# A change to a kernel

A Trainium2 kernel in raw Bass. Each change is traced through the code before it is run; then its result is given, and at the end why.

## The inputs

From the reference program:

~~~python
kernel_name = 'mk_xattn_ffn_d1_seqx_r4_b6be1d'
~~~

The reference program's inputs, by name, type and shape:

~~~text
x: float32 [8, 512, 256]
ctx_1024: float32 [8, 64, 256]
L0_xattn_Wq: float32 [256, 16, 64]
L0_xattn_bq: float32 [16, 64]
L0_xattn_Wk: float32 [256, 16, 64]
L0_xattn_bk: float32 [16, 64]
L0_xattn_Wv: float32 [256, 16, 64]
L0_xattn_bv: float32 [16, 64]
L0_xattn_Wo: float32 [16, 64, 256]
L0_xattn_bo: float32 [256]
L0_ffn_wq: float32 [256, 256]
L0_ffn_wk: float32 [256, 256]
L0_ffn_wv: float32 [256, 256]
L0_ffn_wo: float32 [256, 256]
L0_ffn_w1: float32 [256, 1024]
L0_ffn_w2: float32 [1024, 256]
L0_ffn_w3: float32 [256, 1024]
L0_ffn_attn_norm_w: float32 [256]
L0_ffn_ff_norm_w: float32 [256]
L0_ffn_moe_norm_w: float32 [256]
L0_ffn_router_w: float32 [256, 8]
L0_ffn_ew1: float32 [8, 256, 256]
L0_ffn_ew2: float32 [8, 256, 256]
L0_ffn_ew3: float32 [8, 256, 256]
~~~

## The kernel

This version passes the check below. Parts that the changes do not touch are left out, as marked.

~~~python
from contextlib import ExitStack
import concourse.bass as bass
from concourse import mybir
ALU = mybir.AluOpType
ACT = mybir.ActivationFunctionType
AX = mybir.AxisListType
F32 = mybir.dt.float32
F32R = mybir.dt.float32r
BF16 = mybir.dt.bfloat16
P = 128
B, S, D = 8, 512, 256
T = S // P
KD = D // P
CH, CHD, CK = 16, 64, 64
PAIRS = CH // 2
H, HD = 16, 16
NREP = 6
KREP = NREP * HD
MROWS = 3
G = H // 4
FF = 1024
FB = FF // P
E, EH = 8, 256
EB = EH // P
EPS = 1e-5
REG = S * B + P
MT = 2 * S * B // P + E
EW = (2 * KD + EB) * D
MASKED = -1e30
PBUF = 4
EW_EARLY = 4
Q_PART = (0, 0, 1, 1, 0, 2)
K_PART = (0, 1, 0, 1, 2, 0)
PER = dict(
# ... lines 35 to 37 left out
    pT_ps=8, pT_sb=8, pv_ps=4, xb=1, x1=4, mv2=4, rstd2=4, xn2=4, xT2=2, xn2T=2,
    qk_ps=4, part1=4, rest1=4, part2=4, part3=4, v_ps=4, v_sb=4, lg=4,
    q_out=96, k_out=96, rep_q=96, rep_k=96,
    gmax=1, gexp=1, mask=1, rank_ps=1, slot=1, slot_copy=1, scat=256, dve_step=36, pool_a=5,
    a_ps=44, a_max=44, m_part=3, mT_ps=3, mT_sb=3, m_row=144,
    b_ps=20, b_exp=20, av_ps=4, av_sb=4, avT_ps=4, o_rec=4, o_nrm=4,
    oT_ps=2, oT_sb=2, wo_ps=2, wo_sq=2, wo_ri=1, wo_n=2, h=1, yb=1, hT_ps=2, hT_sb=2, hT_lo=2,
    fu_ps=8, fu_th=8, fu_u=8, fu_g=8, fd_ps=8, fd_sq=1, fd_ri=1, fd_n=1, y=1, y_out=16, pool_f=2,
)
AHEAD = dict(fd_n=1, fd_ps=1, y=1, y_out=16)
def maxima(hp):
    return [("max", hp, t) for t in range(T)]
STEPS = [
# ... lines 51 to 72 left out
def steps_of(attention, net):
    if attention:
        return [s for s in STEPS if net or s[0][0] != "f"]
    return [("f_out_t", G - 1), ("f_o_turn",), ("f_wo",), ("f_o_norm",), ("f_h_turn",)]
def ending():
    order = []
    for m in range(FB + 1):
        if m < FB:
            order += [("fu", m)]
        if m >= 1:
            order += [("fd", m - 1), ("gate", m - 1), ("mix", m - 1), ("mix_sq", m - 1)]
        if m >= 2:
            order += [("mix_y", m - 2)]
    order += [("mix_y", B - 1)]
    return order + [("f_end",), ("f_scale",)]
EARLY = 5 * T
SHIFTS = ((0, 8), (8, 12), (12, 16))
def rep_at(h):
    return h % (H // KD) * KD + h // (H // KD)
def up_banks(b, m):
    return (0, 1) if b is None and m % 2 else (4, 5)
def score_segments(j):
    order = (0, 1, 3, 2) if j % 2 == 0 else (2, 0, 1, 3)
    at = j * 1280
    found = []
    for kb in order:
        n = S - kb * P
        found.append((kb, at, n))
        at += n
    return found
def xattn_ffn(nc, A, out):
    per = PER
    counted = {}
    with ExitStack() as ctx:
        def sb(name, shape, dt=F32):
            return ctx.enter_context(nc.sbuf_tensor(name, shape, dt))
        def sem(name):
            return ctx.enter_context(nc.semaphore(name))
        reps_free = sem("reps_free")
        sems = {n: sem(n) for n in per}
        kv_out = [sem(f"p0_kv_out{i}") for i in range(4)]
        p0 = {n: sem("p0_" + n) for n in ("w_first", "bias_ps", "w_early", "w_mid", "w_late", "norms", "split_hi", "split", "ident", "const", "iota", "tr_ps", "tr_sb", "kv_ps", "kv_sb", "bk")}
        moe = {n: sem("moe_" + n) for n in ("table_step", "table", "ids_off", "ids", "ew_in", "zero", "xs_free", "xT_ps", "xT", "up_ps", "th", "u", "g", "gT_ps", "gT", "dn_ps", "eo")}
        xs_in = [sem(f"xs_in{i}") for i in range(4)]
        ids_in = [sem(f"ids_in{i}") for i in range(4)]
        eo_out = [sem(f"eo_out{i}") for i in range(4)]
        fin = {n: sem("fin_" + n) for n in ("gated", "mix", "sq", "eps", "ri", "scaled", "y", "y_in", "out")}
        got = [sem(f"got{i}") for i in range(PBUF)]
# ... lines 121 to 149 left out
        pad_ids = sb("pad_ids", [P, E + 1], mybir.dt.uint32)
        ids_all = sb("ids_all", [P, 2 * B * T], mybir.dt.uint32)
        zeros = sb("zeros", [P, D])
# ... lines 153 to 156 left out
        def part(a, n):
            return room[:, a:a + n]
# ... lines 159 to 174 left out
        bias_in = part(14336 + 3 * 512, P)[0:3 * PAIRS, :]
        kv_st = part(14336, 2048).rearrange("p (i n) -> p i n", i=4)
        ew = part(0, E * EW)
        base2 = E * EW
        xs = part(base2, 4 * D).rearrange("p (i n) -> p i n", i=4)
        xsT = part(base2 + 1024, 2 * D).rearrange("p (i n) -> p i n", i=2)
        e_th = part(base2 + 1536, 2 * D).rearrange("p (i n) -> p i n", i=2)
        e_uu = part(base2 + 2048, 2 * D).rearrange("p (i n) -> p i n", i=2)
        e_g = part(base2 + 2560, 2 * D).rearrange("p (i n) -> p i n", i=2)
        e_gT = part(base2 + 3072, 2 * D).rearrange("p (i n) -> p i n", i=2)
        eo = part(base2 + 3584, 4 * D).rearrange("p (i n) -> p i n", i=4)
        xin = sb("xin", [P, T, D])
        x1 = sb("x1", [P, T, D])
        xn = sb("xn", [P, T, D])
        yb = sb("yb", [P, T, D])
        xnT = sb("xnT", [P, KD, S])
        xn2T = sb("xn2T", [P, KD, S])
# ... lines 192 to 219 left out
        lg, g_a, g_b, g_c, mask1, mask2, mask, pos = (small[:, i, :, :] for i in range(8))
        g1 = sb("g1", [P, 8, T])
        maskb = sb("maskb", [P, T, E], BF16)
        ahead = sb("ahead", [P, T + 1, E])
        idx_f = sb("idx_f", [P, T, 2])
        idx_u = sb("idx_u", [P, T * 2], mybir.dt.uint32)
        ids_now = sb("ids_now", [P, T * 2], mybir.dt.uint32)
        ids_in_sb = sb("ids_in_sb", [P, 4], mybir.dt.uint32)
        ids_off = sb("ids_off", [P, 4], mybir.dt.uint32)
        ids_u = sb("ids_u", [P, 4], mybir.dt.uint32)
        spare_off = sb("spare_off", [P, MT], mybir.dt.uint32)
# ... lines 231 to 243 left out
        table = sb("table", [P, 2, MT], mybir.dt.uint32)
# ... lines 245 to 247 left out
        pair = part(0, PBUF * 2 * T * D).rearrange("p (i t k d) -> p i t k d", i=PBUF, t=T, k=2)
        mixed = part(8192, PBUF * T * D).rearrange("p (i t d) -> p i t d", i=PBUF, t=T)
        squares_e = part(12288, PBUF * T * D).rearrange("p (i t d) -> p i t d", i=PBUF, t=T)
        y_home = [part(16896 + i * T * D, T * D).rearrange("p (t d) -> p t d", t=T) for i in range(B - 1)]
        ss_e = sb("ss_e", [P, PBUF, T])
        se_e = sb("se_e", [P, PBUF, T])
        ri_e = sb("ri_e", [P, PBUF, T])
        ps = ctx.enter_context(nc.psum_tensor("ps", [P, 8 * 512], F32))
        def bank(i, n=512, at=0):
            return ps[:, i * 512 + at:i * 512 + at + n]
        def internal(name, shape, dt=F32):
            return nc.dram_tensor(name, shape, dt, kind="Internal").ap()
        kt_d = internal("kt_d", (PAIRS, P, B * CK))
        vt_d = internal("vt_d", (PAIRS, P, B * CK))
        parts_d = internal("parts_d", (3, 2, P, KD, S), BF16)
        y_d = internal("y_d", (B, P, T, D))
        xs_d = internal("xs_d", (E * REG + P, D))
        ids_d = internal("ids_d", (E * REG + P, 1), mybir.dt.uint32)
        pair_d = internal("pair_d", (2 * B * S + (E + 1 + MT) * P, D))
        def done(ins, name, n=1):
            counted[name] = counted.get(name, 0) + n
            return ins.then_inc(sems[name], n)
        def need(eng, b, name, k):
            eng.wait_ge(sems[name], b * per[name] + k + AHEAD.get(name, 0))
        def before(eng, b, name):
            if not (isinstance(b, int) and b == 0):
                eng.wait_ge(sems[name], b * per[name] + AHEAD.get(name, 0))
        def carry_wait():
            nc.vector.memset(spare[:, :], 0.0)
        def in_batches(eng, walk, before_last=lambda: None):
            walk(0, None)
            for b in range(1, B):
                walk(b, b - 1)
            before_last()
            walk(None, B - 1)
        def walked(b, c, end=False):
            return ending() if end else steps_of(b is not None, c is not None)
        def in_tiles(eng, walk, peeled=1):
            for q in range(peeled):
                walk(q, q == 0, False)
            with eng.Fori(peeled, MT // 4 - 1, 1) as q:
                walk(q, False, False)
            walk(MT // 4 - 1, False, True)
        x_v = A["x"].rearrange("b (t p) d -> b p t d", p=P)
        o_v = out.rearrange("b (t p) d -> b p t d", p=P)
        def at_batch(v, b):
            return v[b:b + 1, :, :, :].rearrange("a p t d -> p (a t) d") if isinstance(b, int) else v[bass.ds(b, 1), :, :, :].rearrange("a p t d -> p (a t) d")
        def span(b, n):
            return slice(b * n, (b + 1) * n) if isinstance(b, int) else bass.ds(b * n, n)
        block = ctx.enter_context(nc.Block())
        @block.sync
        def _(sp):
            def load_x(b):
                before(sp, b, "xb")
                before(sp, b, "xn1")
                done(sp.dma_start(xin[:, :, :], at_batch(x_v, b)), "x_in", 16)
# ... lines 304 to 306 left out
            for dst, src, name in ((wq_c, "L0_xattn_Wq", "w_first"), (wk_c, "L0_xattn_Wk", "w_early"), (wv_c, "L0_xattn_Wv", "w_early")):
                for k in range(KD):
                    sp.dma_start(dst[:, k, :], A[src].rearrange("m h d -> m (h d)")[k * P:(k + 1) * P, :]).then_inc(p0[name], 16)
            sp.dma_start(wo_c[:, :, :], A["L0_xattn_Wo"].rearrange("h d m -> (h d) m").rearrange("(a p) m -> p a m", p=P)).then_inc(p0["w_mid"], 16)
            sp.dma_start(bo_bc[:, :], A["L0_xattn_bo"].partition_broadcast(P)).then_inc(p0["w_mid"], 16)
# ... lines 312 to 318 left out
            def load_late_weights():
                for dst, src in ((wq, "L0_ffn_wq"), (wk, "L0_ffn_wk")):
                    sp.dma_start(dst[:, :, :], A[src].rearrange("(k p) n -> p k n", p=P)).then_inc(p0["w_late"], 16)
                sp.dma_start(wv[:, :, 0:D], A["L0_ffn_wv"].rearrange("(k p) n -> p k n", p=P)).then_inc(p0["w_late"], 16)
                sp.dma_start(wv[:, :, D:D + E], A["L0_ffn_router_w"].rearrange("(k p) n -> p k n", p=P)).then_inc(p0["w_late"], 16)
                for dst, src in ((wo, "L0_ffn_wo"), (w13_in[0], "L0_ffn_w1"), (w13_in[1], "L0_ffn_w3"), (w2, "L0_ffn_w2")):
                    sp.dma_start(dst[:, :, :], A[src].rearrange("(k p) n -> p k n", p=P)).then_inc(p0["w_late"], 16)
                for dst, src in ((aw_bc, "L0_ffn_attn_norm_w"), (fw_bc, "L0_ffn_ff_norm_w"), (mw_bc, "L0_ffn_moe_norm_w")):
                    sp.dma_start(dst[:, :], A[src].partition_broadcast(P)).then_inc(p0["w_late"], 16)
            def batch(b, c, end=False):
                if b is not None:
                    if c is not None:
                        before(sp, b, "rep_k")
                        sp.sem_inc(reps_free, 1)
                    before(sp, b, "vw_ps")
                    for dst, src in ((k_bd, kt_d), (v_bd, vt_d)):
                        for i in range(2):
                            half = slice(i * CHD, (i + 1) * CHD)
                            done(sp.dma_start(dst[half, :, i * CK:(i + 1) * CK],
                                              src.rearrange("a p n -> p a n")[half, :, span(b, CK)]), "kv_in", 16)
                    if c is not None:
                        load_x(b)
                    else:
                        load_late_weights()
                    for a in range(4):
                        for i, name in enumerate(("part1", "part2", "part3")):
                            need(sp, b, name, a + 1)
                            done(sp.dma_start(parts_d[i, a // 2, :, a % 2, :], parts[i][:, a, :]), ("q_out", "k_out")[a // 2], 16)
                    if c is not None:
                        before(sp, b, "b_ps")
                        sp.sem_inc(reps_free, 1)
                    if c is None:
                        sp.wait_ge(p0["split"], 2)
                    need(sp, b, "k_out", per["k_out"])
                    for j in range(NREP):
                        src = parts_d[K_PART[j], 1, :, :, :].rearrange("(h d) a n -> d h (a n)", d=HD)
                        done(sp.dma_start(k_rep[j:KREP:NREP, :, :].rearrange("d (h a) n -> d h (a n)", a=KD), src), "rep_k", 16)
                    for i, (first_head, end_head) in enumerate(SHIFTS):
                        need(sp, b, "mT_sb", i + 1)
                        if i == 1 and b == B - 1:
                            need(sp, b, "pv_ps", per["pv_ps"])
                            load_experts(range(EW_EARLY))
                        for r in range(MROWS):
                            done(sp.dma_start(q_rep[KREP + r:KREP + r + 1, rep_at(first_head):rep_at(end_head - 1) + 1:KD, :], mT[r * H + first_head:r * H + end_head, i, :]), "m_row", 16)
                if b is not None and c is not None:
                    need(sp, c, "y", 1)
                    done(sp.dma_start(at_batch(y_d, c), yb[:, :, :]), "y_out", 16)
            def tiles(q, is_first, is_last):
                for i in range(4):
                    row = sp.value_load(table[0:1, 1, span(q * 4 + i, 1)], min_val=0, max_val=E * REG)
                    if not is_first:
                        sp.wait_ge(moe["xT_ps"], q * 4 + i - 3)
                        sp.sem_inc(moe["xs_free"], 1)
                    sp.dma_start(xs[:, i, :], xs_d[bass.ds(row, P), :]).then_inc(xs_in[i], 16)
            def load_experts(experts):
                for e in experts:
                    up = ew[:, e * EW:e * EW + 2 * KD * D].rearrange("p (k i n) -> p k i n", k=KD, i=2)
                    down = ew[:, e * EW + 2 * KD * D:(e + 1) * EW].rearrange("p (m n) -> p m n", m=EB)
                    for dst, w in ((up[:, :, 0, :], "L0_ffn_ew1"), (up[:, :, 1, :], "L0_ffn_ew3"), (down, "L0_ffn_ew2")):
                        sp.dma_start(dst, A[w][e, :, :].rearrange("(k p) n -> p k n", p=P)).then_inc(moe["ew_in"], 16)
            def experts_first():
                sp.wait_ge(sems["av_ps"], B * per["av_ps"])
                sp.wait_ge(sems["b_ps"], B * per["b_ps"])
                load_experts(range(EW_EARLY, E))
                sp.wait_ge(moe["table"], 2)
                for e in range(E):
                    row = sp.value_load(zero_row[0:1, e:e + 1], min_val=0, max_val=E * REG - P)
                    sp.dma_start(xs_d[bass.ds(row, P), :], zeros[:, :]).then_inc(moe["zero"], 16)
                    sp.dma_start(ids_d[bass.ds(row, P), :], pad_ids[:, e:e + 1]).then_inc(moe["zero"], 16)
                sp.dma_start(xs_d[E * REG:, :], zeros[:, :]).then_inc(moe["zero"], 16)
                sp.dma_start(ids_d[E * REG:, :], pad_ids[:, E:E + 1]).then_inc(moe["zero"], 16)
                sp.wait_ge(moe["zero"], 16 * 2 * (E + 1))
                sp.wait_ge(sems["scat"], B * per["scat"])
                tiles(0, True, False)
            in_batches(sp, batch, experts_first)
            sp.wait_ge(sems["y_out"], (B - 1) * per["y_out"] + AHEAD["y_out"])
            for q in range(1, B):
                tiles(q, False, False)
                sp.dma_start(y_home[q - 1], at_batch(y_d, q - 1)).then_inc(fin["y_in"], 16)
            with sp.Fori(B, MT // 4, 1) as q:
                tiles(q, False, False)
            sp.wait_ge(moe["dn_ps"], MT)
            for i in range(4):
                sp.wait_ge(eo_out[i], 16 * (MT // 4))
            pairs_v = pair_d[0:2 * B * S, :].rearrange("(b t p k) d -> b p t (k d)", b=B, t=T, k=2)
            def load_pair(n):
                sp.dma_start(pair[:, n % PBUF, :, :, :].rearrange("p t k d -> p t (k d)"), at_batch(pairs_v, n)).then_inc(got[n % PBUF], 16)
            def send_out(n):
                sp.wait_ge(fin["y"], n + 1)
                sp.dma_start(at_batch(o_v, n), y_home[n]).then_inc(fin["out"], 16)
            for n in range(PBUF):
                load_pair(n)
# ... lines 411 to 423 left out
        def _(pool):
# ... lines 425 to 453 left out
            g.memset(ones_b[:, :], 1.0).then_inc(p0["iota"], 1)
            g.memset(zeros[:, :], 0.0).then_inc(p0["iota"], 1)
            g.memset(ahead[:, 0, :], 0.0).then_inc(p0["iota"], 1)
            at = 0
# ... lines 458 to 462 left out
            def carry_wait():
                g.tensor_tensor(spare_p[:, :], neg_half[:, 0:1], neg_half[:, 0:1], ALU.mult)
            def batch(b, c, end=False):
                steps = {"pool_a": 0, "pool_f": 1 if end else 0}
                def rsqrt(n, dst, src, over, name, count, ve):
                    k, w = steps[count], src.shape[-1]
                    steps[count] += 1
                    done(g.tensor_tensor(ve[:, k, 0:w], src, eps[:, over, 0:w], ALU.add), count)
                    need(pool, n, count, k + 1)
                    done(g.tensor_tensor(dst, ve[:, k, 0:w], neg_half[:, 0:w], ALU.pow), name)
                def crossed(t):
                    need(pool, b, "mv2", t + 1)
                    rsqrt(b, rs2[:, t:t + 1], mv2[:, t, 1:2], 0, "rstd2", "pool_a", ve_a)
                for step in walked(b, c, end):
# ... lines 477 to 506 left out
                    elif step[0] == "slots":
                        need(pool, b, "slot", 1)
                        carry_wait()
                        for t in range(T):
                            for k in range(2):
                                done(g.indirect_dma_start(xs_d, bass.IndirectOffsetOnAxis(idx_u[:, 2 * t + k:2 * t + k + 1], 0),
                                                          xn[:, t, :], None), "scat", 16)
                                done(g.indirect_dma_start(ids_d, bass.IndirectOffsetOnAxis(idx_u[:, 2 * t + k:2 * t + k + 1], 0),
                                                          ids_now[:, 2 * t + k:2 * t + k + 1], None), "scat", 16)
                    elif step[0] == "f_end":
                        need(pool, c, "fd_sq", 1)
                        rsqrt(c, ri[:, 1, :], ss[:, 1, :], 1, "fd_ri", "pool_f", ve_f)
# ... lines 519 to 529 left out
            def tiles(q, is_first, is_last):
                for i in range(4):
                    t = q * 4 + i
                    g.tensor_copy(ids_off[:, i:i + 1], spare_off[:, span(t, 1)]).then_inc(moe["ids_off"], 1)
                    pool.wait_ge(moe["ids_off"], t + 1)
                    pool.wait_ge(ids_in[i], q * 16 + 16)
                    g.tensor_tensor(ids_u[:, i:i + 1], ids_in_sb[:, i:i + 1], ids_off[:, i:i + 1], ALU.add).then_inc(moe["ids"], 1)
                    pool.wait_ge(moe["ids"], t + 1)
                    pool.wait_ge(moe["eo"], t + 1)
                    carry_wait()
                    g.indirect_dma_start(pair_d, bass.IndirectOffsetOnAxis(ids_u[:, i:i + 1], 0), eo[:, i, :], None).then_inc(eo_out[i], 16)
            pool.wait_ge(moe["table"], 3)
            in_tiles(pool, tiles)
            for i in range(4):
                pool.wait_ge(eo_out[i], 16 * (MT // 4))
            batch(None, B - 1, end=True)
        @block.tensor
        def _(pe):
# ... lines 548 to 572 left out
            def v_at(kb, h):
                return (kb * H + h) * (HD + 1)
            def batch(b, c, end=False):
                def turn(n, src, banks, waits, name):
                    for t2 in range(2):
                        for w, count in waits(t2):
                            need(pe, n, w, count)
                        for k in range(KD):
                            for t in (2 * t2, 2 * t2 + 1):
                                last = tr(bank(banks[t2], P, (k * 2 + t % 2) * P), src[:, t, k * P:(k + 1) * P], ident[:, :])
                        done(last, name)
                def out_t(n, grp):
                    need(pe, n, "av_sb", grp + 1)
                    if grp:
                        need(pe, n, "o_nrm", grp)
                    if grp < 2:
                        need(pe, n, "mT_sb", grp + 2)
                    for t in range(T):
                        last = tr(bank(5, P, t * P), av[:, t * P:(t + 1) * P], ident[:, :])
                    done(last, "avT_ps")
# ... lines 593 to 789 left out
            def tiles(q, is_first, is_last):
                def turn_x(t, i):
                    pe.wait_ge(xs_in[i % 4], (q + i // 4) * 16 + 16)
                    if not (is_first and i < 2):
                        pe.wait_ge(moe["xT"], t - 1)
                    for k in range(KD):
                        last = tr(bank(i % 2, P, k * P), xs[:, i % 4, k * P:(k + 1) * P], ident[:, :])
                    last.then_inc(moe["xT_ps"], 1)
                def up(t, i):
                    at = pe.value_load(table[0:1, 0, span(t, 1)], min_val=0, max_val=(E - 1) * EW)
                    pe.wait_ge(moe["xT"], t + 1)
                    if not (is_first and i < 2):
                        pe.wait_ge(moe["g"], t - 1)
                    for k in range(KD):
                        last = mm(bank(2 + i % 2), xsT[:, i % 2, k * P:(k + 1) * P], ew[:, bass.ds(at + k * 2 * D, 2 * D)], start=(k == 0), stop=(k == KD - 1))
                    last.then_inc(moe["up_ps"], 1)
                def turn_g(t, i):
                    pe.wait_ge(moe["g"], t + 1)
                    if not (is_first and i < 2):
                        pe.wait_ge(moe["gT"], t - 1)
                    for k in range(EB):
                        last = tr(bank(4 + i % 2, P, k * P), e_g[:, i % 2, k * P:(k + 1) * P], ident[:, :])
                    last.then_inc(moe["gT_ps"], 1)
                def down(t, i):
                    at = pe.value_load(table[0:1, 0, span(t, 1)], min_val=0, max_val=(E - 1) * EW)
                    pe.wait_ge(moe["gT"], t + 1)
                    if not (is_first and i < 2):
                        pe.wait_ge(moe["eo"], t - 1)
                    for m in range(EB):
                        last = mm(bank(6 + i % 2, D), e_gT[:, i % 2, m * P:(m + 1) * P], ew[:, bass.ds(at + KD * 2 * D + m * D, D)], start=(m == 0), stop=(m == EB - 1))
                    last.then_inc(moe["dn_ps"], 1)
                if is_first:
                    turn_x(0, 0)
                for i in range(4):
                    t = q * 4 + i
                    up(t, i)
                    if is_first and i == 2:
                        pe.wait_ge(sems["hT_lo"], B * per["hT_lo"])
                    if not (is_first and i == 0):
                        turn_g(t - 1, (i - 1) % 4 + (0 if i else 8))
                    if not (is_last and i == 3):
                        turn_x(t + 1, i + 1)
                    if not (is_first and i < 2):
                        down(t - 2, (i - 2) % 4 + (0 if i > 1 else 8))
                if is_last:
                    turn_g(t, 3)
                    down(t - 1, 2)
                    down(t, 3)
# ... lines 838 to 840 left out
        def _(act):
            fn = nc.scalar.activation
            for i in range(6):
                act.wait_ge(p0["tr_ps"], i + 1)
                src = bank(i)
                if i < 2:
                    fn(ctxT[:, i, :], src, ACT.Copy).then_inc(p0["tr_sb"], 1)
                else:
                    k, a0 = (i - 2) // 2, (i - 2) % 2 * 4
                    fn(wqT[:, a0:a0 + 4, k * P:(k + 1) * P], src.rearrange("p (a n) -> p a n", a=4), ACT.Copy).then_inc(p0["tr_sb"], 1)
            for i in range(2 * PAIRS):
                act.wait_ge(p0["kv_ps"], i + 1)
# ... lines 853 to 856 left out
                if i % 2 == 0:
                    fn(kv_st[:, i % 4, :], bank(6 + i % 2), ACT.Identity, bias=bk[:, i // 2:i // 2 + 1], scale=CHD ** -0.5).then_inc(p0["kv_sb"], 1)
                else:
                    fn(kv_st[:, i % 4, :], bank(6 + i % 2), ACT.Identity, bias=bv[:, i // 2:i // 2 + 1]).then_inc(p0["kv_sb"], 1)
            act.wait_ge(p0["kv_sb"], 16)
            def batch(b, c, end=False):
                def spread(n, dst, banks, src_name, name):
                    for t2 in range(2):
                        need(act, n, src_name, t2 + 1)
                        done(fn(dst[:, :, t2 * 2 * P:(t2 + 1) * 2 * P], bank(banks[t2]).rearrange("p (k n) -> p k n", k=KD), ACT.Copy), name)
                for step in walked(b, c, end):
# ... lines 868 to 898 left out
                    elif kind == "qk":
# ... lines 900 to 906 left out
                        if c is None:
                            act.wait_ge(p0["w_late"], 16 * 11)
                            for w, src in zip((w1, w3), w13_in):
                                fn(w[:, 0, :, :], src, ACT.Copy).then_inc(p0["split_hi"], 1)
                        need(act, b, "rest1", 4)
                        done(fn(parts[1][:, 3, :], rest[:, 1, :], ACT.Copy), "part2")
                    elif kind == "v":
                        for t in range(T):
                            need(act, b, "lg", t + 1)
                            done(fn(v_heads[:, t, :, 0:HD], bank(t, D).rearrange("p (h d) -> p h d", h=H), ACT.Copy), "v_sb")
                    elif kind == "route":
# ... lines 918 to 927 left out
                    elif kind == "score":
                        grp, u = step[1:]
                        n = grp * 5 + u
                        need(act, b, "b_ps", n + 1)
                        if u == 0 and grp >= 2:
                            need(act, b, "av_ps", grp - 1)
                        done(fn(prob[:, grp % 2, u * 1024:(u + 1) * 1024], ps[:, n % 2 * 1024:n % 2 * 1024 + 1024], ACT.Exp), "b_exp")
                    elif kind == "value":
                        grp = step[1]
                        need(act, b, "av_ps", grp + 1)
                        if grp:
                            need(act, b, "avT_ps", grp)
                        done(fn(av[:, :], bank(4), ACT.Copy), "av_sb")
                    elif kind == "f_o_turn":
                        spread(c, oT, (6, 7), "oT_ps", "oT_sb")
                    elif kind == "f_wo":
                        for i in range(2):
# ... lines 945 to 979 left out
            def tiles(q, is_first, is_last):
                def x_out(t, i):
                    act.wait_ge(moe["xT_ps"], t + 1)
                    if not (is_first and i < 2):
                        act.wait_ge(moe["up_ps"], t - 1)
                    fn(xsT[:, i % 2, :], bank(i % 2, D), ACT.Copy).then_inc(moe["xT"], 1)
                def eo_copy(t, i, sent):
                    if sent is not None:
                        act.wait_ge(eo_out[i], sent * 16)
                    row = act.value_load(table[0:1, 1, span(t, 1)], min_val=0, max_val=E * REG)
                    act.dma_start(ids_in_sb[:, i:i + 1], ids_d[bass.ds(row, P), :]).then_inc(ids_in[i], 16)
                    act.wait_ge(moe["dn_ps"], t + 1)
                    fn(eo[:, i, :], bank(6 + i % 2, D), ACT.Copy).then_inc(moe["eo"], 1)
                if is_first:
                    x_out(0, 0)
                for i in range(4):
                    t = q * 4 + i
                    act.wait_ge(moe["up_ps"], t + 1)
                    if not (is_first and i < 2):
                        act.wait_ge(moe["u"], t - 1)
                    fn(e_th[:, i % 2, :], bank(2 + i % 2, D), ACT.Tanh, scale=0.5).then_inc(moe["th"], 1)
                    if not (is_last and i == 3):
                        x_out(t + 1, i + 1)
                    if i >= 2:
                        eo_copy(t - 2, i - 2, None if is_first else q)
                    elif not is_first:
                        eo_copy(t - 2, i + 2, None if isinstance(q, int) and q == 1 else q - 1)
                if is_last:
                    eo_copy(t - 1, 2, q)
                    eo_copy(t, 3, q)
            act.wait_ge(moe["zero"], 16 * 2 * (E + 1))
            act.wait_ge(sems["scat"], B * per["scat"])
            in_tiles(act, tiles, 2)
            batch(None, B - 1, end=True)
        @block.vector
        def _(dve):
            v = nc.vector
            dve.wait_ge(p0["bias_ps"], 1)
            for i, (dst, scale) in enumerate(((bq, 1.0), (bk, CHD ** -0.5), (bv, 1.0))):
                v.tensor_scalar(dst[:, :], bank(7, PAIRS, i * PAIRS), scale, None, ALU.mult).then_inc(p0["bk"], 1)
            dve.wait_ge(p0["bk"], 3)
            dve.wait_ge(p0["const"], 9)
            dve.wait_ge(p0["iota"], 9)
            at = 0
            for dst, n, scale in ((e_less, E, 1.0), (e_row, E, REG / 4), (tile_at, S * B // P, 1.0), (tile_no, MT, 1.0),
                                  (pad_ids, E + 1, 1.0), (ids_all, 2 * B * T, 1.0)):
                v.tensor_scalar(dst[:, :], iotas[:, at:at + n], scale, None, ALU.mult).then_inc(p0["const"], 1)
                at += n
            dve.wait_ge(p0["const"], 15)
            n_link = [0]
            def chain(ins):
                n_link[0] += 1
                ins.then_inc(moe["table_step"], 1)
                dve.wait_ge(moe["table_step"], n_link[0])
            def make_table():
                dve.wait_ge(sems["slot"], B)
                counts = ahead[:, 0, :]
                v.tensor_tensor(n_tiles[:, :], counts, e_row[:, :], ALU.add).then_inc(moe["table_step"], 1)
                n_link[0] += 1
                dve.wait_ge(moe["table_step"], n_link[0])
                v.tensor_copy(zero_row[:, :], n_tiles[:, :]).then_inc(moe["table"], 1)
                dve.wait_ge(moe["table"], 1)
                chain(v.tensor_tensor(cmp_j[:, :, :], counts.unsqueeze(2).to_broadcast([P, E, S * B // P]),
                                      tile_at[:, :].unsqueeze(1).to_broadcast([P, E, S * B // P]), ALU.is_gt))
# ... lines 1044 to 1064 left out
                chain(v.tensor_tensor(row, row, start, ALU.mult))
                v.tensor_scalar(table[:, 1, :], row, float(E * REG), None, ALU.add).then_inc(moe["table"], 1)
                chain(v.tensor_scalar(start, tile_no[:, :], total, None, ALU.is_ge))
                chain(v.tensor_tensor(start, start, tile_no[:, :], ALU.mult))
                v.tensor_scalar(spare_off[:, :], start, float(P), None, ALU.mult).then_inc(moe["table"], 1)
            def batch(b, c, end=False):
                links = [0]
                def link(ins):
                    links[0] += 1
                    done(ins, "dve_step")
                    need(dve, b, "dve_step", links[0])
                def per_tile(x):
                    return x.unsqueeze(2).to_broadcast([P, T, E])
                def per_expert(x):
                    return x.unsqueeze(1).to_broadcast([P, T, E])
                def out_t(n, grp):
                    need(dve, n, "avT_ps", grp + 1)
                    t4 = bank(5).rearrange("p (t j c) -> p t j c", t=T, j=4)
                    done(v.reciprocal(orec[:, :, :], t4[:, :, :, HD]), "o_rec")
                    need(dve, n, "o_rec", grp + 1)
                    done(v.tensor_tensor(o_tok[:, :, grp * 64:(grp + 1) * 64].rearrange("p t (j d) -> p t j d", j=4), t4[:, :, :, 0:HD],
                                         orec[:, :, :].unsqueeze(3).to_broadcast([P, T, 4, HD]), ALU.mult), "o_nrm")
                def normed(t):
                    need(dve, b, "rstd2", t + 1)
                    if t == 0 and c is not None:
                        need(dve, c, "hT_ps", 2)
                        need(dve, c, "yb", 1)
                    done(v.tensor_scalar(xn[:, t, :], x1[:, t, :], mv2[:, t, 0:1], rs2[:, t:t + 1], ALU.subtract, ALU.mult), "xn2")
                for step in walked(b, c, end):
# ... lines 1094 to 1179 left out
                        done(v.tensor_tensor(g_a, lg, per_tile(g1[:, 0, :]), ALU.subtract), "gmax")
# ... lines 1181 to 1192 left out
                        done(v.tensor_tensor(maskb[:, :, :], mask1, mask2, ALU.add), "mask")
                        done(v.tensor_copy(gate_all[:, span(b, 2 * T)], gate_b[:, :, :].rearrange("p t k -> p (t k)")), "slot_copy")
                    elif kind == "slots":
# ... lines 1196 to 1204 left out
                        before(dve, b, "scat")
                        link(v.tensor_copy(idx_u[:, :], idx_f[:, :, :].rearrange("p t k -> p (t k)")))
                        link(v.tensor_copy(ahead[:, 0, :], ahead[:, T, :]))
                        done(v.tensor_copy(ids_now[:, :], ids_all[:, span(b, 2 * T)]), "slot")
                    elif kind == "max":
                        hp, t = step[1:]
                        nmax = hp * T + t
# ... lines 1212 to 1215 left out
                            done(v.tensor_reduce(nm[:, t, 2 * hp:2 * hp + 2], pair_ps, AX.X, ALU.max, negate=True), "a_max")
# ... lines 1217 to 1219 left out
                                done(v.tensor_reduce(nm[:, t, 2 * hp + i:2 * hp + i + 1], bank(6 + i, (t + 1) * P), AX.X, ALU.max, negate=True), "a_max")
# ... lines 1221 to 1272 left out
                    elif kind == "mix_y":
# ... lines 1274 to 1281 left out
                        if n < B - 1:
                            v.tensor_tensor(y_home[n], y_home[n], mixed[:, n % PBUF, :, :], ALU.add).then_inc(fin["y"], 1)
                        else:
                            need(dve, c, "yb", 1)
# ... lines 1286 to 1303 left out
            def tiles(q, is_first, is_last):
                def g_out(t, i):
                    dve.wait_ge(moe["gT_ps"], t + 1)
                    if not (is_first and i < 2):
                        dve.wait_ge(moe["dn_ps"], t - 1)
                    v.tensor_copy(e_gT[:, i % 2, :], bank(4 + i % 2, D)).then_inc(moe["gT"], 1)
                for i in range(4):
                    t = q * 4 + i
                    if not (is_first and i == 0):
                        g_out(t - 1, (i - 1) % 4 + (0 if i else 8))
                    dve.wait_ge(moe["th"], t + 1)
                    v.scalar_tensor_tensor(e_uu[:, i % 2, :], e_th[:, i % 2, :], 1.0, bank(2 + i % 2, D), ALU.add, ALU.mult).then_inc(moe["u"], 1)
                    dve.wait_ge(moe["u"], t + 1)
                    if not (is_first and i < 2):
                        dve.wait_ge(moe["gT_ps"], t - 1)
                    v.scalar_tensor_tensor(e_g[:, i % 2, :], e_uu[:, i % 2, :], 0.5, bank(2 + i % 2, D, D), ALU.mult, ALU.mult).then_inc(moe["g"], 1)
                if is_last:
                    g_out(t, 3)
# ... lines 1322 to 1326 left out
_INS = ['x', 'ctx_1024', 'L0_xattn_Wq', 'L0_xattn_bq', 'L0_xattn_Wk', 'L0_xattn_bk', 'L0_xattn_Wv', 'L0_xattn_bv',
# ... lines 1328 to 1330 left out
def kernel(**inputs):
# ... lines 1332 to 1336 left out
    for name in _INS:
        a = np.ascontiguousarray(inputs[name])
        arrays[f"in_{name}"] = a
        args[name] = nc.dram_tensor(f"in_{name}", a.shape, mybir.dt.from_np(a.dtype), kind="ExternalInput").ap()
    out = nc.dram_tensor("out_x", (B, S, D), F32, kind="ExternalOutput").ap()
# ... lines 1342 to 1345 left out
~~~

## The check

Each version is built for the chip and then run in the instruction-level simulator with its race detector on. The run must end, and the outputs must be finite and agree with the reference within bounds. A version can fail by a data race, a semaphore race, a deadlock, NaN or inf, wrong values, a read of memory that it has not written, or a refusal by the build. The simulator fills memory that was never written with NaN and refuses most reads of bytes that still belong to an earlier tile.

## Change 1, to the kernel above

~~~diff
--- before.py
+++ after.py
@@ -24,6 +24,7 @@
 EB = EH // P
 EPS = 1e-5
 REG = S * B + P
+XW = D + 4
 MT = 2 * S * B // P + E
 EW = (2 * KD + EB) * D
 MASKED = -1e30
@@ -38,7 +39,7 @@
     pT_ps=8, pT_sb=8, pv_ps=4, xb=1, x1=4, mv2=4, rstd2=4, xn2=4, xT2=2, xn2T=2,
     qk_ps=4, part1=4, rest1=4, part2=4, part3=4, v_ps=4, v_sb=4, lg=4,
     q_out=96, k_out=96, rep_q=96, rep_k=96,
-    gmax=1, gexp=1, mask=1, rank_ps=1, slot=1, slot_copy=1, scat=256, dve_step=36, pool_a=5,
+    gmax=1, gexp=1, mask=1, rank_ps=1, slot=1, xk=1, slot_copy=1, scat=128, dve_step=37, pool_a=5,
     a_ps=44, a_max=44, m_part=3, mT_ps=3, mT_sb=3, m_row=144,
     b_ps=20, b_exp=20, av_ps=4, av_sb=4, avT_ps=4, o_rec=4, o_nrm=4,
     oT_ps=2, oT_sb=2, wo_ps=2, wo_sq=2, wo_ri=1, wo_n=2, h=1, yb=1, hT_ps=2, hT_sb=2, hT_lo=2,
@@ -114,7 +115,6 @@
         p0 = {n: sem("p0_" + n) for n in ("w_first", "bias_ps", "w_early", "w_mid", "w_late", "norms", "split_hi", "split", "ident", "const", "iota", "tr_ps", "tr_sb", "kv_ps", "kv_sb", "bk")}
         moe = {n: sem("moe_" + n) for n in ("table_step", "table", "ids_off", "ids", "ew_in", "zero", "xs_free", "xT_ps", "xT", "up_ps", "th", "u", "g", "gT_ps", "gT", "dn_ps", "eo")}
         xs_in = [sem(f"xs_in{i}") for i in range(4)]
-        ids_in = [sem(f"ids_in{i}") for i in range(4)]
         eo_out = [sem(f"eo_out{i}") for i in range(4)]
         fin = {n: sem("fin_" + n) for n in ("gated", "mix", "sq", "eps", "ri", "scaled", "y", "y_in", "out")}
         got = [sem(f"got{i}") for i in range(PBUF)]
@@ -175,8 +175,8 @@
         bias_in = part(14336 + 3 * 512, P)[0:3 * PAIRS, :]
         kv_st = part(14336, 2048).rearrange("p (i n) -> p i n", i=4)
         ew = part(0, E * EW)
-        base2 = E * EW
-        xs = part(base2, 4 * D).rearrange("p (i n) -> p i n", i=4)
+        base2 = E * EW + 16
+        xs = part(base2 - 16, 4 * XW).rearrange("p (i n) -> p i n", i=4)
         xsT = part(base2 + 1024, 2 * D).rearrange("p (i n) -> p i n", i=2)
         e_th = part(base2 + 1536, 2 * D).rearrange("p (i n) -> p i n", i=2)
         e_uu = part(base2 + 2048, 2 * D).rearrange("p (i n) -> p i n", i=2)
@@ -185,7 +185,9 @@
         eo = part(base2 + 3584, 4 * D).rearrange("p (i n) -> p i n", i=4)
         xin = sb("xin", [P, T, D])
         x1 = sb("x1", [P, T, D])
-        xn = sb("xn", [P, T, D])
+        xn_id = sb("xn_id", [P, T, XW])
+        xn = xn_id[:, :, 0:D]
+        xk_id = part(11264, T * XW).rearrange("p (t w) -> p t w", t=T)
         yb = sb("yb", [P, T, D])
         xnT = sb("xnT", [P, KD, S])
         xn2T = sb("xn2T", [P, KD, S])
@@ -223,8 +225,6 @@
         ahead = sb("ahead", [P, T + 1, E])
         idx_f = sb("idx_f", [P, T, 2])
         idx_u = sb("idx_u", [P, T * 2], mybir.dt.uint32)
-        ids_now = sb("ids_now", [P, T * 2], mybir.dt.uint32)
-        ids_in_sb = sb("ids_in_sb", [P, 4], mybir.dt.uint32)
         ids_off = sb("ids_off", [P, 4], mybir.dt.uint32)
         ids_u = sb("ids_u", [P, 4], mybir.dt.uint32)
         spare_off = sb("spare_off", [P, MT], mybir.dt.uint32)
@@ -248,7 +248,7 @@
         pair = part(0, PBUF * 2 * T * D).rearrange("p (i t k d) -> p i t k d", i=PBUF, t=T, k=2)
         mixed = part(8192, PBUF * T * D).rearrange("p (i t d) -> p i t d", i=PBUF, t=T)
         squares_e = part(12288, PBUF * T * D).rearrange("p (i t d) -> p i t d", i=PBUF, t=T)
-        y_home = [part(16896 + i * T * D, T * D).rearrange("p (t d) -> p t d", t=T) for i in range(B - 1)]
+        y_home = [part(16912 + i * T * D, T * D).rearrange("p (t d) -> p t d", t=T) for i in range(B - 1)]
         ss_e = sb("ss_e", [P, PBUF, T])
         se_e = sb("se_e", [P, PBUF, T])
         ri_e = sb("ri_e", [P, PBUF, T])
@@ -261,8 +261,7 @@
         vt_d = internal("vt_d", (PAIRS, P, B * CK))
         parts_d = internal("parts_d", (3, 2, P, KD, S), BF16)
         y_d = internal("y_d", (B, P, T, D))
-        xs_d = internal("xs_d", (E * REG + P, D))
-        ids_d = internal("ids_d", (E * REG + P, 1), mybir.dt.uint32)
+        xs_d = internal("xs_d", (E * REG + P, XW))
         pair_d = internal("pair_d", (2 * B * S + (E + 1 + MT) * P, D))
         def done(ins, name, n=1):
             counted[name] = counted.get(name, 0) + n
@@ -294,6 +293,12 @@
             return v[b:b + 1, :, :, :].rearrange("a p t d -> p (a t) d") if isinstance(b, int) else v[bass.ds(b, 1), :, :, :].rearrange("a p t d -> p (a t) d")
         def span(b, n):
             return slice(b * n, (b + 1) * n) if isinstance(b, int) else bass.ds(b * n, n)
+        def load_experts(queue, experts):
+            for e in experts:
+                up = ew[:, e * EW:e * EW + 2 * KD * D].rearrange("p (k i n) -> p k i n", k=KD, i=2)
+                down = ew[:, e * EW + 2 * KD * D:(e + 1) * EW].rearrange("p (m n) -> p m n", m=EB)
+                for dst, w in ((up[:, :, 0, :], "L0_ffn_ew1"), (up[:, :, 1, :], "L0_ffn_ew3"), (down, "L0_ffn_ew2")):
+                    queue.dma_start(dst, A[w][e, :, :].rearrange("(k p) n -> p k n", p=P)).then_inc(moe["ew_in"], 16)
         block = ctx.enter_context(nc.Block())
         @block.sync
         def _(sp):
@@ -355,11 +360,11 @@
                         done(sp.dma_start(k_rep[j:KREP:NREP, :, :].rearrange("d (h a) n -> d h (a n)", a=KD), src), "rep_k", 16)
                     for i, (first_head, end_head) in enumerate(SHIFTS):
                         need(sp, b, "mT_sb", i + 1)
-                        if i == 1 and b == B - 1:
-                            need(sp, b, "pv_ps", per["pv_ps"])
-                            load_experts(range(EW_EARLY))
                         for r in range(MROWS):
                             done(sp.dma_start(q_rep[KREP + r:KREP + r + 1, rep_at(first_head):rep_at(end_head - 1) + 1:KD, :], mT[r * H + first_head:r * H + end_head, i, :]), "m_row", 16)
+                    if b == B - 1:
+                        need(sp, b, "pv_ps", per["pv_ps"])
+                        load_experts(sp, range(EW_EARLY))
                 if b is not None and c is not None:
                     need(sp, c, "y", 1)
                     done(sp.dma_start(at_batch(y_d, c), yb[:, :, :]), "y_out", 16)
@@ -368,25 +373,19 @@
                     row = sp.value_load(table[0:1, 1, span(q * 4 + i, 1)], min_val=0, max_val=E * REG)
                     if not is_first:
                         sp.wait_ge(moe["xT_ps"], q * 4 + i - 3)
+                        sp.wait_ge(moe["ids"], q * 4 + i - 3)
                         sp.sem_inc(moe["xs_free"], 1)
-                    sp.dma_start(xs[:, i, :], xs_d[bass.ds(row, P), :]).then_inc(xs_in[i], 16)
-            def load_experts(experts):
-                for e in experts:
-                    up = ew[:, e * EW:e * EW + 2 * KD * D].rearrange("p (k i n) -> p k i n", k=KD, i=2)
-                    down = ew[:, e * EW + 2 * KD * D:(e + 1) * EW].rearrange("p (m n) -> p m n", m=EB)
-                    for dst, w in ((up[:, :, 0, :], "L0_ffn_ew1"), (up[:, :, 1, :], "L0_ffn_ew3"), (down, "L0_ffn_ew2")):
-                        sp.dma_start(dst, A[w][e, :, :].rearrange("(k p) n -> p k n", p=P)).then_inc(moe["ew_in"], 16)
+                    sp.dma_start(xs[:, i, 0:D + 1], xs_d[bass.ds(row, P), 0:D + 1]).then_inc(xs_in[i], 16)
             def experts_first():
                 sp.wait_ge(sems["av_ps"], B * per["av_ps"])
                 sp.wait_ge(sems["b_ps"], B * per["b_ps"])
-                load_experts(range(EW_EARLY, E))
                 sp.wait_ge(moe["table"], 2)
                 for e in range(E):
                     row = sp.value_load(zero_row[0:1, e:e + 1], min_val=0, max_val=E * REG - P)
-                    sp.dma_start(xs_d[bass.ds(row, P), :], zeros[:, :]).then_inc(moe["zero"], 16)
-                    sp.dma_start(ids_d[bass.ds(row, P), :], pad_ids[:, e:e + 1]).then_inc(moe["zero"], 16)
-                sp.dma_start(xs_d[E * REG:, :], zeros[:, :]).then_inc(moe["zero"], 16)
-                sp.dma_start(ids_d[E * REG:, :], pad_ids[:, E:E + 1]).then_inc(moe["zero"], 16)
+                    sp.dma_start(xs_d[bass.ds(row, P), 0:D], zeros[:, :]).then_inc(moe["zero"], 16)
+                    sp.dma_start(xs_d[bass.ds(row, P), D:D + 1], pad_ids[:, e:e + 1].bitcast(F32), allow_slow_non_contiguous=True).then_inc(moe["zero"], 16)
+                sp.dma_start(xs_d[E * REG:, 0:D], zeros[:, :]).then_inc(moe["zero"], 16)
+                sp.dma_start(xs_d[E * REG:, D:D + 1], pad_ids[:, E:E + 1].bitcast(F32), allow_slow_non_contiguous=True).then_inc(moe["zero"], 16)
                 sp.wait_ge(moe["zero"], 16 * 2 * (E + 1))
                 sp.wait_ge(sems["scat"], B * per["scat"])
                 tiles(0, True, False)
@@ -509,10 +508,9 @@
                         carry_wait()
                         for t in range(T):
                             for k in range(2):
+                                need(pool, b, "a_max", 1 * (2 * t + k) + 1)
                                 done(g.indirect_dma_start(xs_d, bass.IndirectOffsetOnAxis(idx_u[:, 2 * t + k:2 * t + k + 1], 0),
-                                                          xn[:, t, :], None), "scat", 16)
-                                done(g.indirect_dma_start(ids_d, bass.IndirectOffsetOnAxis(idx_u[:, 2 * t + k:2 * t + k + 1], 0),
-                                                          ids_now[:, 2 * t + k:2 * t + k + 1], None), "scat", 16)
+                                                          (xn_id, xk_id)[k][:, t, 0:D + 1], None), "scat", 16)
                     elif step[0] == "f_end":
                         need(pool, c, "fd_sq", 1)
                         rsqrt(c, ri[:, 1, :], ss[:, 1, :], 1, "fd_ri", "pool_f", ve_f)
@@ -532,8 +530,10 @@
                     t = q * 4 + i
                     g.tensor_copy(ids_off[:, i:i + 1], spare_off[:, span(t, 1)]).then_inc(moe["ids_off"], 1)
                     pool.wait_ge(moe["ids_off"], t + 1)
-                    pool.wait_ge(ids_in[i], q * 16 + 16)
-                    g.tensor_tensor(ids_u[:, i:i + 1], ids_in_sb[:, i:i + 1], ids_off[:, i:i + 1], ALU.add).then_inc(moe["ids"], 1)
+                    pool.wait_ge(xs_in[i], q * 16 + 16)
+                    if not (isinstance(q, int) and q == 0):
+                        pool.wait_ge(eo_out[i], q * 16)
+                    g.tensor_tensor(ids_u[:, i:i + 1], xs[:, i, D:D + 1].bitcast(mybir.dt.uint32), ids_off[:, i:i + 1], ALU.add).then_inc(moe["ids"], 1)
                     pool.wait_ge(moe["ids"], t + 1)
                     pool.wait_ge(moe["eo"], t + 1)
                     carry_wait()
@@ -911,6 +911,10 @@
                         need(act, b, "rest1", 4)
                         done(fn(parts[1][:, 3, :], rest[:, 1, :], ACT.Copy), "part2")
                     elif kind == "v":
+                        need(act, b, "xn2", T)
+                        need(act, b, "pT_ps", 2 * T)
+                        before(act, b, "scat")
+                        done(fn(xk_id[:, :, 0:D], xn, ACT.Copy), "xk")
                         for t in range(T):
                             need(act, b, "lg", t + 1)
                             done(fn(v_heads[:, t, :, 0:HD], bank(t, D).rearrange("p (h d) -> p h d", h=H), ACT.Copy), "v_sb")
@@ -929,6 +933,8 @@
                         grp, u = step[1:]
                         n = grp * 5 + u
                         need(act, b, "b_ps", n + 1)
+                        if u == 0 and grp == 1:
+                            need(act, b, "scat", per["scat"])
                         if u == 0 and grp >= 2:
                             need(act, b, "av_ps", grp - 1)
                         done(fn(prob[:, grp % 2, u * 1024:(u + 1) * 1024], ps[:, n % 2 * 1024:n % 2 * 1024 + 1024], ACT.Exp), "b_exp")
@@ -938,6 +944,9 @@
                         if grp:
                             need(act, b, "avT_ps", grp)
                         done(fn(av[:, :], bank(4), ACT.Copy), "av_sb")
+                        if b == B - 1 and grp == G - 1:
+                            act.wait_ge(sems["b_ps"], B * per["b_ps"])
+                            load_experts(act, range(EW_EARLY, E))
                     elif kind == "f_o_turn":
                         spread(c, oT, (6, 7), "oT_ps", "oT_sb")
                     elif kind == "f_wo":
@@ -986,8 +995,6 @@
                 def eo_copy(t, i, sent):
                     if sent is not None:
                         act.wait_ge(eo_out[i], sent * 16)
-                    row = act.value_load(table[0:1, 1, span(t, 1)], min_val=0, max_val=E * REG)
-                    act.dma_start(ids_in_sb[:, i:i + 1], ids_d[bass.ds(row, P), :]).then_inc(ids_in[i], 16)
                     act.wait_ge(moe["dn_ps"], t + 1)
                     fn(eo[:, i, :], bank(6 + i % 2, D), ACT.Copy).then_inc(moe["eo"], 1)
                 if is_first:
@@ -1007,8 +1014,6 @@
                 if is_last:
                     eo_copy(t - 1, 2, q)
                     eo_copy(t, 3, q)
-            act.wait_ge(moe["zero"], 16 * 2 * (E + 1))
-            act.wait_ge(sems["scat"], B * per["scat"])
             in_tiles(act, tiles, 2)
             batch(None, B - 1, end=True)
         @block.vector
@@ -1205,7 +1210,10 @@
                         before(dve, b, "scat")
                         link(v.tensor_copy(idx_u[:, :], idx_f[:, :, :].rearrange("p t k -> p (t k)")))
                         link(v.tensor_copy(ahead[:, 0, :], ahead[:, T, :]))
-                        done(v.tensor_copy(ids_now[:, :], ids_all[:, span(b, 2 * T)]), "slot")
+                        ids_b = ids_all[:, span(b, 2 * T)].rearrange("p (t k) -> p t k", k=2)
+                        link(v.tensor_copy(xn_id[:, :, D:D + 1].bitcast(mybir.dt.uint32), ids_b[:, :, 0:1]))
+                        need(dve, b, "xk", 1)
+                        done(v.tensor_copy(xk_id[:, :, D:D + 1].bitcast(mybir.dt.uint32), ids_b[:, :, 1:2]), "slot")
                     elif kind == "max":
                         hp, t = step[1:]
                         nmax = hp * T + t
~~~

### Trace

1. Hunks in order.
 - Constants: `XW = D + 4` = 260; `xk=1`, `scat=128`, `dve_step=37`.
 - Semaphores: `ids_in` goes.
 - Room: `base2 = E * EW + 16`; `xs` becomes 4 rows of 260; `xn_id` [128,4,260] with `xn` as its first 256 columns; `xk_id = part(11264, T * XW)`; `y_home` from 16912.
 - DRAM: `ids_d` goes and `xs_d` gets 260 columns.
 - `load_experts(queue, experts)` becomes shared.
 - SP: the early experts move after the `m_row` DMAs; `tiles` waits on `ids`; pads write columns 0:D and D.
 - Pool: one scatter per (t,k), paced by `a_max`; ids come from `xs` column D; new `eo_out` wait.
 - Act: `xk` copy in "v", `scat` wait at score group 1, late experts after the last value group, id loads and two waits removed.
 - DVE: two id-column copies, with `slot` on the second.

2. Layout in fp32 elements. EW = (4+2)*256 = 1536, so `ew` is 0..12288. `xs` is 12288..13328. base2 = 12304, and `xsT` starts at base2+1024 = 13328, exactly where `xs` ends. `eo` is 15888..16912, and `y_home[0]` starts at 16912. The last home is 16912+6144 = 23056..24080, where the old end was 24064. The declaration of `room` is left out, so whether 16 more elements fit cannot be settled. `xk_id` is 11264..12304: inside expert 7's weights, plus the first 16 elements of `xs`.

3. Counts. Scatter: 4*2 DMAs of 16 = 128 per batch, matching `scat=128`; waits written as `B * per["scat"]` follow it. DVE: one new `link` beside the old ones gives 37. `xk` is incremented once per batch. The pads still issue 2 DMAs for each of 8 experts plus a final 2, so 18*16 equals `16 * 2 * (E + 1)`.

4. Is `xk_id` complete before the scatter reads it? Act writes columns 0:D after `need(act, b, "xn2", T)`. DVE waits `need(dve, b, "xk", 1)`, writes column D and increments `slot`. Pool waits `slot` and then scatters 0:D+1, so 257 written elements leave and columns 257..259 are never read. The `xn_id` id column is written under `link`, which waits for it before `slot`. Batch 0 needs `xk`=1, batch 3 needs 4, batch 7 needs 8. Every byte has a writer.

5. WAR on those buffers. Act in batch 3 waits `before(act, b, "scat")` = 3*128 before it rewrites `xk_id`. DVE's id writes follow `before(dve, b, "scat")`. Could a later writer of `xn` overtake Act's read of it? DVE's `normed` of the next batch comes after DVE waited on `xk`, so that read is ordered.

6. Other tenants of 11264..12304. Act waits `pT_ps` = 8 for this batch, and TensorE completes matmuls in order, so prior-batch value matmuls are also done. Group 1 of `prob` is withheld by `need(act, b, "scat", per["scat"])`, which guards the second half if `prob` lies there. The placements of `prob`, `parts` and `w13_in` are left out; in batch 0 a `w13_in` reader on another engine would be ordered by nothing printed. Open, with no evidence of an overlap.

7. Act loads experts 4..7 into 6144..12288. At group 3 of batch 7 it has waited `av_ps` = 7*4+4 = 32, then `b_ps` = 160. These are the same two totals that SP used before. `scat` of batch 7 reached its full count earlier on Act at score group 1, so the scatter has finished reading `xk_id`. `ew_in` still totals 24*16; two queues now feed it, which suits a wait on the full total. PE's wait on it is left out.

8. Does SP's first `xs` load damage the last 16 elements of `xk_id`? `experts_first` has `sp.wait_ge(sems["scat"], B * per["scat"])` ahead of `tiles(0, True, False)`. Closed.

9. Slot reuse of `xs`. SP for tile t waits `xT_ps` ≥ t-3 and `ids` ≥ t-3. At t=4 both need 1, meaning tile 0 has been transposed by PE and its id read by Pool. At t=71 both need 68. Pool reads column D after `xs_in[i]` ≥ 16q+16, and that DMA brings 0:D+1. Both readers release the slot.

10. Reuse of `ids_u[i]`: previously Act's chain protected it. Now Pool itself waits `eo_out[i]` ≥ 16q for q ≥ 1, the full count of the q earlier scatters from that slot. For q=1 that is 16, the scatter of tile i. As the Trainium skill's DMA page says, only the full increment means the data landed, and that is what is waited for.

11. Could the tile loop lock? The load of tile t+4 needs `ids` of t, which follows Pool's wait for `eo` of t-1, which needs `down(t - 1)` in PE trip t+1. Trip t+1 transposes x of t+2, whose load needs `ids` of t-2, hence `eo` of t-3 and `down` in trip t-1. The dependence points backwards each time.

12. Removed Act waits on `zero` and `scat`. They guarded the `ids_d` read, which is gone, and also preceded writes to `xsT`, `e_th` and `eo`. The first `x_out` needs `xT_ps`, which needs `xs_in`, which SP raises only after `zero` and `scat`. Later writes descend from the same chain.

13. Pacing: the scatter waits `a_max` from 1 to 8 in the batch, while Act's score group 1 waits for all scatters. Scores of group 0 need shift rows for heads 0..8, and those come from pairs 0..3, at least 16 maxima. So eight maxima do not wait on score group 1. Could a Pool step after "slots" be needed for those maxima? `STEPS` is left out; the printed lines show no such cycle.

14. Legality. The Pool add has uint32 inputs and output, all in SBUF; the Trainium skill's GPSIMD page gives an exact integer add when all three share one 32-bit integer dtype. Ids reach at most 8192+81*128 = 18560, and DVE's uint32-to-uint32 copies of them are exact. The fp32-labelled DMAs carry the bits uncast. The scatter gives 257 source elements against an `xs_d` row of 260; the row stride is 260, and whether the builder demands equal widths is not shown. `xn` as a strided slice suits every printed use: `xn[:, t, :]` and Act's 3-D copy.

15. DRAM. Pad rows start at each expert's final count, so they are disjoint from scattered rows; the two pad DMAs split columns 0:D and D. Tile loads come after both totals. Every read row has both parts written.

16. Weighing: no certain fault appears. The riskiest access is `xk_id` inside shared room, closed against the scatter and `prob` by `need(act, b, "scat", per["scat"])` and the `pT_ps` wait. What remains is unseen: other tenants of that range, the room's length and the builder's view of the 257-wide scatter. The expected result is a pass, with a data race as the nearest alternative.

Verdict before the run: it passes the check (chance of passing: 69 in 100).

### Result

The version passed the check. It also gave the right result on a Trainium2 chip.

## Why change 1 passed

A near version failed with a data race:

~~~text
RaceCondition: Single-core race (core 0)
WRITE(ids_u) without proper synchronization with prior op READ(ids_u) that updates eo_out0 to 16, but this WRITE only waited on eo_out0 >= 0.
Prior Instruction I-2197 :  PL DMACopy out=[dt.float32@pair_d_set:[[256, 18560], [1, 256]]] in=[dt.float32@room_set+15888:[[24576, 128], [1, 256]], dt.uint32@ids_u_set:[[4, 128], [1, 1]], R[Pool_last_index_2195]] queue=qPoolDynamic mode=Copy oob_is_err=True cce_op=AluOpType.bypass single_packet=False ant_dge_precooked=False  update:S[eo_out0]+=16
[cut]
~~~

From that version to this one:

~~~diff
--- before.py
+++ after.py
@@ -532,4 +532,6 @@
                     pool.wait_ge(moe["ids_off"], t + 1)
                     pool.wait_ge(xs_in[i], q * 16 + 16)
+                    if not (isinstance(q, int) and q == 0):
+                        pool.wait_ge(eo_out[i], q * 16)
                     g.tensor_tensor(ids_u[:, i:i + 1], xs[:, i, D:D + 1].bitcast(mybir.dt.uint32), ids_off[:, i:i + 1], ALU.add).then_inc(moe["ids"], 1)
                     pool.wait_ge(moe["ids"], t + 1)
~~~

The easiest place to break is the reuse of `ids_u[:, i:i + 1]`. Pool writes the offset, an asynchronous indirect DMA reads it, and four tiles later Pool writes the same slot. Before the change, Act's `act.wait_ge(eo_out[i], sent * 16)` came before the DMA that raised `ids_in[i]`, and Pool waited on `ids_in[i]` before its add. So the earlier scatter had finished.

The change brings the id in with `xs` and deletes that path. `pool.wait_ge(xs_in[i], q * 16 + 16)` says that the new row landed, not that the earlier scatter had finished. Act's wait now reaches Pool through `moe["eo"]`, which Pool awaits after the add.

The near version lacks `pool.wait_ge(eo_out[i], q * 16)`. Its message names the pair: the DMA that reads `ids_u` and raises `eo_out0` to 16, and a write that "only waited on eo_out0 >= 0". With the line, the write for q = 1 waits for 16, the full increment of slot 0's first scatter; for q = 2 it waits for 32.

The deciding rule is that an indirect DMA's offsets stay in use until its full completion count. The Trainium skill's DMA page says only the full 16 per DMA means all data landed, and the message enforces the same. The version also gave the right result on a chip; the near version on a chip is not run.

The trace in hindsight. The forecast was right. Step 10 decided it: it names Act's former chain and the new Pool wait, with 16 for q = 1, which is exactly what the near version lacked. 

Step 2 left the length of `room` open; the message's 24576 elements per partition hold the last `y_home` end of 24080. The pass settles, for the checker, the builder's view of the 257-wide scatter (step 14) and the unseen tenants of `xk_id`'s range (step 6).

Step 13 rests on left-out `STEPS`, and step 7 leaves PE's wait on `ew_in` unseen. Step 16 ranked `xk_id` as riskiest, although the fault nearest at hand was the `ids_u` slot of step 10.

To carry over. When a change removes a load whose issuer also waited for a slot's earlier DMA, check that the engine rewriting that slot's offsets still waits, before its write, for the full completion count of the DMA that reads them.
